# Recommendation tower: embedding lookups, pairwise feature products, and a three-layer MLP

A Trainium2 kernel in raw Bass, and a series of changes to it. Each change is traced through the code, then its result is given.

The kernel handles 512 samples in four tiles of 128. Seven small tables are looked up by one-hot matmuls, with each table split into high and low parts, while the GPSIMD queue gathers rows of the other nineteen tables for the tensor engine to transpose. For every tile the tensor engine forms products of the 27 features per sample, and the scalar and vector engines evacuate, transpose and pack the 351 pairs, which then pass through three matmul layers to one output per sample. The eight PSUM banks have fixed roles: 0 and 1 hold `ps_feat`, 2 to 5 hold the two `ps_gram` buffers (4 and 5 also serve `ps_lookup`), 6 is `ps_zt` and 7 is `ps_mlp`, while tile 2 borrows banks 2 and 3 late in the run. Each engine follows its own hand-ordered queue, and counting semaphores are all that orders one engine against another.

## The inputs

The reference program's inputs, by name, type and shape:

~~~text
r_dense_features: float32 [512, 128]
ids: int32 [512, 26]
tbl_0: float32 [1250, 128]
tbl_1: float32 [12500, 128]
tbl_2: float32 [1000, 128]
tbl_3: float32 [1000, 128]
tbl_4: float32 [1000, 128]
tbl_5: float32 [1250, 128]
tbl_6: float32 [12500, 128]
tbl_7: float32 [125000, 128]
tbl_8: float32 [12500, 128]
tbl_9: float32 [1000, 128]
tbl_10: float32 [1000, 128]
tbl_11: float32 [1250, 128]
tbl_12: float32 [12500, 128]
tbl_13: float32 [12500, 128]
tbl_14: float32 [1250, 128]
tbl_15: float32 [1250, 128]
tbl_16: float32 [1250, 128]
tbl_17: float32 [1000, 128]
tbl_18: float32 [1000, 128]
tbl_19: float32 [1250, 128]
tbl_20: float32 [1000, 128]
tbl_21: float32 [12500, 128]
tbl_22: float32 [1000, 128]
tbl_23: float32 [1250, 128]
tbl_24: float32 [1250, 128]
tbl_25: float32 [1250, 128]
W_top1: float32 [607, 512]
b_top1: float32 [512]
W_top2: float32 [512, 256]
b_top2: float32 [256]
W_top3: float32 [256, 1]
~~~

## The kernel

This version passes the check below.

~~~python
import concourse.bass as bass
from concourse import mybir
from contextlib import ExitStack
P = 128
B, D = 512, 128
TABLES = 26
F = TABLES + 1
TILES = B // P
S, Q = 4, 32
BLOCK = 32
PER_DMA = P // BLOCK
BLOCKS = B // BLOCK
R = P // BLOCK
E = Q // R
ONEHOT = [2, 3, 4, 9, 10, 17, 18]
NOH = len(ONEHOT)
OH_ROWS, OH_CHUNKS = 1000, 8
OH_K = OH_ROWS // OH_CHUNKS
GATHERED = [t for t in range(TABLES) if t not in ONEHOT]
NGA = len(GATHERED)
NWIDE = NGA % PER_DMA
SLOTS = [t + 1 for t in ONEHOT] + [0] + [t + 1 for t in GATHERED]
DENSE_SLOT = NOH
DMAS = NGA // PER_DMA
TILE_DMAS = NWIDE + R * DMAS
WIDE_SLOT = DENSE_SLOT + 1
GATHER_SLOT = WIDE_SLOT + NWIDE
PARTS = [(0, DMAS - 1), (DMAS - 1, DMAS)]
ROW_BUFS, WIDE_BUFS = R, 2
FP = 32
G1 = F - 1
PAIRS = F * (F - 1) // 2
PAIR_CHUNKS = 3
PC = PAIRS // PAIR_CHUNKS
H1, H2 = 512, 256
M1, M2 = H1 // P, H2 // P
QB = 4
BANKS = E // QB
WARM_UP = 20
RAW_BUFS, PART_BUFS = 3, 3
OH_BUFS, OH_BUFS_A = 10, 2
ACT_CHUNK = OH_CHUNKS - 1
HALF = OH_CHUNKS // 2
PACK = 5
STARTS = range(1, F - 1, PACK)
def rectangle(a):
    return [(f, g) for g in range(a, min(a + PACK, F)) for f in range(a)]
def diagonal(n):
    return [(a + i, a + i + n) for a in STARTS for i in range(PACK - n)]
PACKED = {}
ORDER = []
for part, members in ([(("rectangle", a), rectangle(a)) for a in (*STARTS, F - 1)]
                      + [(("diagonal", n), diagonal(n)) for n in range(1, PACK)]):
    PACKED[part] = len(ORDER)
    ORDER += members
assert NOH == R + 3
assert len(ORDER) == len(set(ORDER)) == PAIRS
LATE = 14
def tower(nc, ids_gather, ids_oh, dense, tables, gather_tables, w1_dense, w1_pairs, b1, w2, b2, w3, y):
    f32, f32r, i32 = mybir.dt.float32, mybir.dt.float32r, mybir.dt.int32
    ALU, ACT = mybir.AluOpType, mybir.ActivationFunctionType
    with ExitStack() as ctx:
        def sb(name, shape, dt=f32):
            return ctx.enter_context(nc.sbuf_tensor(name, shape, dt))
        def sem(name):
            return ctx.enter_context(nc.semaphore(name))
        ids_sb = sb("ids_sb", [P, TILES + 1, TILE_DMAS], i32)
        index = sb("index", [P, TILES * TILE_DMAS], i32)
        ids_rep = sb("ids_rep", [P, NOH, B], i32)
        dense_sb = sb("dense_sb", [P, TILES, D])
        wide = sb("wide", [P, WIDE_BUFS, NWIDE, D])
        rows = sb("rows", [P, ROW_BUFS, DMAS, D])
        feat = sb("feat", [P, TILES, Q, S, FP])
        ident = sb("ident", [P, P])
        row_no_i = sb("row_no_i", [P, OH_CHUNKS], i32)
        row_no = sb("row_no", [P, OH_CHUNKS])
        minus_row_no = sb("minus_row_no", [P, 1])
        distance = sb("distance", [P, B])
        raw = sb("raw", [P, RAW_BUFS, OH_CHUNKS, D])
        hi = sb("hi", [P, PART_BUFS, OH_CHUNKS, D], f32r)
        lo = sb("lo", [P, PART_BUFS, OH_CHUNKS, D], f32r)
        onehot = sb("onehot", [P, OH_BUFS, B], f32r)
        onehot_a = sb("onehot_a", [P, OH_BUFS_A, B], f32r)
        gram = sb("gram", [P, 2, Q, G1])
        turned = sb("turned", [P, G1, Q])
        packed = sb("packed", [P, PAIRS])
        pairsT = sb("pairsT", [PC, PAIR_CHUNKS, P])
        wd = sb("wd", [P, 2, H1])
        wds = sb("wds", [P, H1])
        wp = sb("wp", [PC, PAIR_CHUNKS, H1])
        w2_sb = sb("w2_sb", [P, M1, H2])
        w3_sb = sb("w3_sb", [P, M2])
        b1_sb = sb("b1_sb", [P, M1])
        b2_sb = sb("b2_sb", [P, M2])
        h1 = sb("h1", [P, M1, P])
        h2 = sb("h2", [P, M2, P])
        y_sb = sb("y_sb", [1, B])
        BANK = 512
        ps = ctx.enter_context(nc.psum_tensor("ps", [P, 8, BANK], f32))
        ps_feat = [ps[:, 0], ps[:, 1]]
        ps_gram = [ps[:, 2:4], ps[:, 4:6]]
        ps_lookup = [ps[:, 4], ps[:, 5]]
        ps_zt = ps[:, 6]
        ps_mlp = ps[:, 7]
        ps_h2b = [ps_zt if t != TILES - 2 else ps_gram[0][:, 1] for t in range(TILES)]
        ps_y = [ps_mlp if t != TILES - 2 else ps_gram[0][:, 0] for t in range(TILES)]
        ids_landed, ids_oh_landed = sem("ids_landed"), [sem(f"ids_oh_landed{i}") for i in range(NOH)]
        dense_landed, w1_landed, w23_landed = sem("dense_landed"), sem("w1_landed"), sem("w23_landed")
        raw_landed = [[sem(f"raw_landed{i}_{half}") for half in range(2)] for i in range(RAW_BUFS)]
        rows_landed = [[sem(f"rows_landed{h}_{j}") for j in range(len(PARTS))] for h in range(ROW_BUFS)]
        wide_landed = [sem(f"wide_landed{i}") for i in range(WIDE_BUFS)]
        wide_done, wide_out = sem("wide_done"), sem("wide_out")
        index_ready, dense_done, dense_out = sem("index_ready"), sem("dense_done"), sem("dense_out")
        distance_ready, onehot_ready_a = sem("distance_ready"), sem("onehot_ready_a")
        ident_ready, row_no_made, row_no_ready, pad_ready = (sem("ident_ready"), sem("row_no_made"),
                                                             sem("row_no_ready"), sem("pad_ready"))
        hi_ready, lo_ready, onehot_ready, onehot_used, lookup_out = (
            sem("hi_ready"), sem("lo_ready"), sem("onehot_ready"), sem("onehot_used"), sem("lookup_out"))
        feat_done, feat_out = sem("feat_done"), sem("feat_out")
        gram_done, gram_out_v, gram_out_a = sem("gram_done"), sem("gram_out_v"), sem("gram_out_a")
        turned_ready, packed_v, packed_a = sem("turned_ready"), sem("packed_v"), sem("packed_a")
        zt_done, zt_out, wds_ready = sem("zt_done"), sem("zt_out"), sem("wds_ready")
        h1a_done, h1b_done, h1a_out, h1b_out = sem("h1a_done"), sem("h1b_done"), sem("h1a_out"), sem("h1b_out")
        h2a_done, h2b_done, h2a_out, h2b_out = sem("h2a_done"), sem("h2b_done"), sem("h2a_out"), sem("h2b_out")
        y_done, y_out, y_stored = sem("y_done"), sem("y_out"), sem("y_stored")
        def slot_of_all_rows(slot):
            return feat[:, :, :, :, slot].rearrange("d t (r e) s -> d (t r) s e", e=E)
        def pads(t0, t1):
            return feat[:, t0:t1, :, :, F:FP].rearrange("d t q s f -> d (t q s) f")
        def product_block(r, s, banks):
            products = ps_gram[r % 2][:, :, 0:QB * S * G1].rearrange("p k (i s g) -> p k i s g", s=S, g=G1)
            return products[s * Q:(s + 1) * Q, banks, :, s, :]
        def gram_block(t, r, s, banks):
            return gram[s * Q:(s + 1) * Q, t % 2, r * E:(r + 1) * E, :].rearrange(
                "p (k i) g -> p k i g", i=QB)[:, banks]
        def evacuations(t, r):
            if t * R + r == BLOCKS - 1:
                return [slice(k, k + 1) for k in range(BANKS)]
            return [slice(0, BANKS)]
        block = ctx.enter_context(nc.Block())
        @block.gpsimd
        def _(pool):
            pool.iota(row_no_i[:, :], pattern=[[1, OH_CHUNKS]], base=0,
                      channel_multiplier=OH_CHUNKS).then_inc(row_no_made, 1)
            pool.memset(ident[:, :], 0.0).then_inc(ident_ready, 1)
            pool.wait_ge(ident_ready, 1)
            pool.affine_select(out=ident[:, :], in_=ident[:, :], compare_op=ALU.not_equal, fill=1.0, base=0,
                               pattern=[[-1, P]], channel_multiplier=1).then_inc(ident_ready, 1)
            pool.memset(pads(0, TILES // 2), 0.0).then_inc(pad_ready, 1)
            pool.wait_ge(index_ready, 1)
            def gather(out, t, n):
                return pool.indirect_dma_start(
                    out=out, out_offset=None, in_=gather_tables,
                    in_offset=bass.IndirectOffsetOnAxis(ap=index[:, t * TILE_DMAS + n:t * TILE_DMAS + n + 1], axis=0))
            def gather_tile(t):
                if t >= WIDE_BUFS:
                    pool.wait_ge(wide_done, t - WIDE_BUFS + 1)
                for m in range(NWIDE):
                    gather(wide[:, t % WIDE_BUFS, m, :], t, m).then_inc(wide_landed[t % WIDE_BUFS], 16)
                for slot in range(R):
                    if t:
                        pool.wait_ge(feat_done, (t - 1) * R * len(PARTS) + (slot + 1) * len(PARTS))
                    for j, (a, b) in enumerate(PARTS):
                        for m in range(a, b):
                            gather(rows[:, slot, m, :], t, NWIDE + slot * DMAS + m).then_inc(rows_landed[slot][j], 16)
            for t in range(TILES):
                gather_tile(t)
        @block.sync
        def _(sp):
            sp.dma_start(ids_sb[:, :, :], ids_gather).then_inc(ids_landed, 16)
            def load_ids(i):
                sp.dma_start(ids_rep[:, i, :], ids_oh[i, :].partition_broadcast(P)).then_inc(ids_oh_landed[i], 16)
            def load_table(i):
                src = tables[ONEHOT[i]].rearrange("(p c) d -> p c d", c=OH_CHUNKS)
                for half in range(2):
                    c = half * HALF
                    for a, b in ((0, 112), (112, OH_K)):
                        sp.dma_start(raw[a:b, i % RAW_BUFS, c:c + HALF],
                                     src[a:b, c:c + HALF]).then_inc(raw_landed[i % RAW_BUFS][half], 16)
            load_ids(0)
            load_table(0)
            load_ids(1)
            load_table(1)
            load_ids(2)
            sp.dma_start(dense_sb[:, :, :], dense.rearrange("(t p) d -> p t d", p=P)).then_inc(dense_landed, 16)
            load_table(2)
            for i in range(RAW_BUFS, NOH):
                load_ids(i)
            for i in range(RAW_BUFS, NOH):
                sp.wait_ge(lo_ready, 2 * (i - RAW_BUFS + 1))
                load_table(i)
            sp.dma_start(wd[:, :, :], w1_dense.rearrange("(k p) n -> p k n", p=P)).then_inc(w1_landed, 16)
            sp.dma_start(wp[:, :, :], w1_pairs.rearrange("(k p) n -> p k n", p=PC)).then_inc(w1_landed, 16)
            sp.dma_start(b1_sb[:, :], b1).then_inc(w1_landed, 16)
            sp.dma_start(w2_sb[:, :, :], w2.rearrange("(k p) n -> p k n", p=P)).then_inc(w23_landed, 16)
            sp.dma_start(w3_sb[:, :], w3).then_inc(w23_landed, 16)
            sp.dma_start(b2_sb[:, :], b2).then_inc(w23_landed, 16)
            sp.wait_ge(y_out, TILES)
            sp.dma_start(y.rearrange("b o -> o b"), y_sb[:, :]).then_inc(y_stored, 16)
            sp.wait_ge(y_stored, 16)
        @block.scalar
        def _(act):
            def high_part(i):
                if i >= PART_BUFS:
                    act.wait_ge(onehot_used, OH_CHUNKS * (i - PART_BUFS + 1))
                for half in range(2):
                    c = half * HALF
                    act.wait_ge(raw_landed[i % RAW_BUFS][half], 32 * (i // RAW_BUFS + 1))
                    nc.scalar.activation(hi[0:OH_K, i % PART_BUFS, c:c + HALF], raw[0:OH_K, i % RAW_BUFS, c:c + HALF],
                                         ACT.Copy).then_inc(hi_ready, 1)
            def lookup_evacuate(i):
                act.wait_ge(onehot_used, OH_CHUNKS * (i + 1))
                for a, b in ((0, R), (R, BLOCKS)) if i == NOH - 1 else ((0, BLOCKS),):
                    nc.scalar.activation(
                        slot_of_all_rows(i)[:, a:b],
                        ps_lookup[i % 2][:, a * BLOCK:b * BLOCK].rearrange("d (k s e) -> d k s e", s=S, e=E),
                        ACT.Copy).then_inc(lookup_out, 1)
            def dense_evacuate():
                act.wait_ge(dense_done, 1)
                nc.scalar.activation(
                    slot_of_all_rows(DENSE_SLOT),
                    ps_zt[:, :].rearrange("d (k s e) -> d k s e", s=S, e=E), ACT.Copy).then_inc(dense_out, 1)
            def one_hot(i):
                if i == 0:
                    act.wait_ge(row_no_ready, 2)
                act.wait_ge(ids_oh_landed[i], 16)
                if i >= OH_BUFS_A:
                    act.wait_ge(onehot_used, OH_CHUNKS * (i - OH_BUFS_A + 1))
                if i:
                    act.wait_ge(onehot_ready_a, i)
                nc.scalar.activation(distance[0:OH_K, :], ids_rep[0:OH_K, i], ACT.Abs,
                                     bias=minus_row_no[0:OH_K, :]).then_inc(distance_ready, 1)
                act.wait_ge(distance_ready, i + 1)
                nc.scalar.activation(onehot_a[0:OH_K, i % OH_BUFS_A], distance[0:OH_K, :], ACT.Relu, bias=1.0,
                                     scale=-1.0).then_inc(onehot_ready_a, 1)
            def wide_evacuate(t):
                act.wait_ge(wide_done, t + 1)
                for m in range(NWIDE):
                    last = nc.scalar.activation(
                        slot_of_all_rows(WIDE_SLOT + m)[:, t * R:(t + 1) * R],
                        ps_feat[0][:, m * P:(m + 1) * P].rearrange("d (r s e) -> d r s e", s=S, e=E), ACT.Copy)
                last.then_inc(wide_out, 1)
            def feat_evacuate(k):
                t, r = divmod(k, R)
                for j, (a, b) in enumerate(PARTS):
                    act.wait_ge(feat_done, k * len(PARTS) + j + 1)
                    first = GATHER_SLOT + a * PER_DMA
                    nc.scalar.activation(
                        feat[:, t, r * E:(r + 1) * E, :, first:first + (b - a) * PER_DMA].rearrange("d e s f -> d f s e"),
                        ps_feat[j][:, 0:(b - a) * P].rearrange("d (f s e) -> d f s e", s=S, e=E),
                        ACT.Copy).then_inc(feat_out, 1)
            def gram_evacuate(t, r):
                if t >= 2:
                    act.wait_ge(turned_ready, 2 * (t - 1))
                for banks in evacuations(t, r):
                    act.wait_ge(gram_done, (t * R + r) * BANKS + banks.stop)
                    for s in range(S // 2):
                        last = nc.scalar.activation(gram_block(t, r, s, banks), product_block(r, s, banks), ACT.Copy)
                last.then_inc(gram_out_a, 1)
            def pack(t, starts, last):
                for a in starts:
                    n = min(PACK, F - a)
                    at = PACKED["rectangle", a]
                    step = nc.scalar.activation(packed[:, at:at + n * a].rearrange("p (g f) -> p g f", f=a),
                                                turned[:, a - 1:a - 1 + n, 0:a], ACT.Copy)
                if last:
                    step.then_inc(packed_a, 1)
            def pack_tile(t):
                act.wait_ge(turned_ready, 2 * t + 1)
                if t:
                    act.wait_ge(zt_done, t)
                pack(t, [a for a in (*STARTS, F - 1) if a >= LATE], False)
                act.wait_ge(turned_ready, 2 * t + 2)
                pack(t, [a for a in STARTS if a < LATE], True)
            def h1_first_half(t):
                act.wait_ge(h1a_done, t + 1)
                if t == 0:
                    act.wait_ge(w1_landed, 48)
                for m in range(M1 // 2):
                    last = nc.scalar.activation(h1[:, m, :], ps_mlp[:, m * P:(m + 1) * P], ACT.Relu,
                                                bias=b1_sb[:, m:m + 1])
                last.then_inc(h1a_out, 1)
            def h2_first_half(t):
                act.wait_ge(h2a_done, t + 1)
                if t == 0:
                    act.wait_ge(w23_landed, 48)
                nc.scalar.activation(h2[:, 0, :], ps_mlp[:, 0:P], ACT.Relu, bias=b2_sb[:, 0:1]).then_inc(h2a_out, 1)
            high_part(0)
            one_hot(0)
            high_part(1)
            for i in range(NOH):
                if i + 1 < NOH:
                    one_hot(i + 1)
                if i + 2 < NOH:
                    high_part(i + 2)
                lookup_evacuate(i)
                if i == 0:
                    dense_evacuate()
                elif i == 1:
                    wide_evacuate(0)
                elif i != NOH - 2:
                    feat_evacuate(min(i - 2, R - 1))
            gram_evacuate(0, 0)
            wide_evacuate(1)
            gram_evacuate(0, 1)
            feat_evacuate(R)
            gram_evacuate(0, 2)
            feat_evacuate(R + 1)
            gram_evacuate(0, 3)
            pack_tile(0)
            gram_evacuate(1, 0)
            gram_evacuate(1, 1)
            feat_evacuate(R + 2)
            h1_first_half(0)
            feat_evacuate(R + 3)
            h2_first_half(0)
            wide_evacuate(2)
            gram_evacuate(1, 2)
            feat_evacuate(2 * R)
            gram_evacuate(1, 3)
            feat_evacuate(2 * R + 1)
            pack_tile(1)
            gram_evacuate(2, 0)
            gram_evacuate(2, 1)
            feat_evacuate(2 * R + 2)
            h1_first_half(1)
            feat_evacuate(2 * R + 3)
            h2_first_half(1)
            wide_evacuate(3)
            gram_evacuate(2, 2)
            feat_evacuate(3 * R)
            gram_evacuate(2, 3)
            pack_tile(2)
            feat_evacuate(3 * R + 1)
            gram_evacuate(3, 0)
            gram_evacuate(3, 1)
            h1_first_half(2)
            feat_evacuate(3 * R + 2)
            feat_evacuate(3 * R + 3)
            gram_evacuate(3, 2)
            gram_evacuate(3, 3)
            t = TILES - 1
            pack_tile(t)
            h2_first_half(2)
            h1_first_half(t)
            h2_first_half(t)
        @block.vector
        def _(dve):
            def low_part(i, half):
                dve.wait_ge(hi_ready, 2 * i + half + 1)
                if i >= PART_BUFS:
                    dve.wait_ge(onehot_used, OH_CHUNKS * (i - PART_BUFS + 1))
                c = half * HALF
                nc.vector.tensor_tensor(lo[0:OH_K, i % PART_BUFS, c:c + HALF], raw[0:OH_K, i % RAW_BUFS, c:c + HALF],
                                        hi[0:OH_K, i % PART_BUFS, c:c + HALF].bitcast(f32),
                                        ALU.subtract).then_inc(lo_ready, 1)
            def one_hots(i, c0, c1):
                if c0 == 0:
                    dve.wait_ge(ids_oh_landed[i], 16)
                for c in range(c0, c1):
                    n = i * ACT_CHUNK + c
                    if n >= OH_BUFS:
                        old_i, old_c = divmod(n - OH_BUFS, ACT_CHUNK)
                        dve.wait_ge(onehot_used, old_i * OH_CHUNKS + old_c + 1)
                    nc.vector.tensor_scalar(onehot[0:OH_K, n % OH_BUFS], ids_rep[0:OH_K, i],
                                            row_no[0:OH_K, c:c + 1], None, ALU.is_equal).then_inc(onehot_ready, 1)
            def gram_evacuate(t, r):
                for banks in evacuations(t, r):
                    dve.wait_ge(gram_done, (t * R + r) * BANKS + banks.stop)
                    for s in range(S // 2, S):
                        last = nc.vector.tensor_copy(gram_block(t, r, s, banks), product_block(r, s, banks))
                last.then_inc(gram_out_v, 1)
            def turn(t):
                dve.wait_ge(gram_out_v, (t + 1) * R)
                dve.wait_ge(gram_out_a, (t + 1) * R)
                if t:
                    dve.wait_ge(packed_a, t)
                    dve.wait_ge(packed_v, t)
                for a, b in ((LATE, F), (1, LATE)):
                    nc.vector.transpose(turned[:, a - 1:b - 1, :], gram[:, t % 2, :, a - 1:b - 1]
                                        .rearrange("p q g -> p g q")).then_inc(turned_ready, 1)
            def pack_diagonals(t):
                dve.wait_ge(turned_ready, 2 * t + 2)
                if t:
                    dve.wait_ge(zt_done, t)
                for n in range(1, PACK):
                    at, k = PACKED["diagonal", n], PACK - n
                    last = nc.vector.tensor_copy(
                        packed[:, at:at + k * len(STARTS)].rearrange("p (k i) -> p k i", i=k),
                        bass.AP(tensor=turned, offset=n * Q + 1,
                                ap=[[G1 * Q, P], [PACK * (Q + 1), len(STARTS)], [Q + 1, k]]))
                last.then_inc(packed_v, 1)
            def zt_evacuate(t):
                dve.wait_ge(zt_done, t + 1)
                for a, b in ((0, 1), (1, PAIR_CHUNKS)):
                    nc.vector.tensor_copy(pairsT[:, a:b, :], ps_zt[0:PC, a * P:b * P]
                                          .rearrange("p (c b) -> p c b", b=P)).then_inc(zt_out, 1)
            def h1_second_half(t):
                dve.wait_ge(h1b_done, t + 1)
                for m in range(M1 // 2, M1):
                    k = m - M1 // 2
                    nc.vector.tensor_scalar(h1[:, m, :], ps_zt[:, k * P:(k + 1) * P], b1_sb[:, m:m + 1], 0.0,
                                            ALU.add, ALU.max).then_inc(h1b_out, 1)
            def h2_second_half(t):
                dve.wait_ge(h2b_done, t + 1)
                if t == 0:
                    dve.wait_ge(w23_landed, 48)
                nc.vector.tensor_scalar(h2[:, 1, :], ps_h2b[t][:, 0:P], b2_sb[:, 1:2], 0.0,
                                        ALU.add, ALU.max).then_inc(h2b_out, 1)
            def y_evacuate(t):
                dve.wait_ge(y_done, t + 1)
                nc.vector.tensor_copy(y_sb[0:1, t * P:(t + 1) * P].rearrange("o (r s e) -> o s r e", r=R, s=S),
                                      ps_y[t][0:1, 0:P].rearrange("o (s r e) -> o s r e", s=S, r=R)).then_inc(y_out, 1)
            dve.wait_ge(row_no_made, 1)
            nc.vector.tensor_copy(row_no[:, :], row_no_i[:, :]).then_inc(row_no_ready, 1)
            dve.wait_ge(row_no_ready, 1)
            nc.vector.tensor_scalar(minus_row_no[:, :], row_no[:, ACT_CHUNK:ACT_CHUNK + 1], -1.0, None,
                                    ALU.mult).then_inc(row_no_ready, 1)
            nc.vector.memset(pads(TILES // 2, TILES), 0.0).then_inc(pad_ready, 1)
            dve.wait_ge(ids_landed, 16)
            nc.vector.tensor_tensor(index[:, :].rearrange("p (t m) -> p t m", m=TILE_DMAS), ids_sb[:, 0:TILES, :],
                                    ids_sb[:, TILES:TILES + 1, :].to_broadcast([P, TILES, TILE_DMAS]),
                                    ALU.add).then_inc(index_ready, 1)
            one_hots(0, 0, 3)
            low_part(0, 0)
            one_hots(0, 3, HALF)
            low_part(0, 1)
            one_hots(0, HALF, ACT_CHUNK)
            for i in range(1, NOH):
                one_hots(i, 0, 1)
                low_part(i, 0)
                one_hots(i, 1, HALF)
                low_part(i, 1)
                one_hots(i, HALF, ACT_CHUNK)
            dve.wait_ge(w1_landed, 48)
            nc.vector.tensor_tensor(wds[:, :], wd[:, 0, :], wd[:, 1, :], ALU.add).then_inc(wds_ready, 1)
            for r in range(R):
                gram_evacuate(0, r)
            for t in range(1, TILES - 1):
                turn(t - 1)
                pack_diagonals(t - 1)
                gram_evacuate(t, 0)
                gram_evacuate(t, 1)
                zt_evacuate(t - 1)
                h1_second_half(t - 1)
                h2_second_half(t - 1)
                gram_evacuate(t, 2)
                if t == 1:
                    y_evacuate(0)
                gram_evacuate(t, 3)
            turn(2)
            pack_diagonals(2)
            gram_evacuate(3, 0)
            y_evacuate(1)
            zt_evacuate(2)
            gram_evacuate(3, 1)
            h1_second_half(2)
            gram_evacuate(3, 2)
            gram_evacuate(3, 3)
            turn(3)
            pack_diagonals(3)
            h2_second_half(2)
            zt_evacuate(3)
            y_evacuate(2)
            h1_second_half(TILES - 1)
            h2_second_half(TILES - 1)
            y_evacuate(TILES - 1)
        @block.tensor
        def _(pe):
            def lookup(i):
                if i >= 2:
                    pe.wait_ge(lookup_out, i - 1)
                for c in range(OH_CHUNKS):
                    if c % HALF == 0:
                        pe.wait_ge(hi_ready, 2 * i + c // HALF + 1)
                    if c == ACT_CHUNK:
                        pe.wait_ge(onehot_ready_a, i + 1)
                        matrix = onehot_a[0:OH_K, i % OH_BUFS_A]
                    else:
                        pe.wait_ge(onehot_ready, i * ACT_CHUNK + c + 1)
                        matrix = onehot[0:OH_K, (i * ACT_CHUNK + c) % OH_BUFS]
                    nc.tensor.matmul(ps_lookup[i % 2][:, :], hi[0:OH_K, i % PART_BUFS, c], matrix,
                                     start=(c == 0), stop=False)
                    if c % HALF == 0:
                        pe.wait_ge(lo_ready, 2 * i + c // HALF + 1)
                    last = nc.tensor.matmul(ps_lookup[i % 2][:, :], lo[0:OH_K, i % PART_BUFS, c], matrix,
                                            start=False, stop=(c == OH_CHUNKS - 1))
                    last.then_inc(onehot_used, 1)
            def dense_transpose():
                pe.wait_ge(dense_landed, 16)
                for t in range(TILES):
                    last = nc.tensor.transpose(ps_zt[:, t * P:(t + 1) * P], dense_sb[:, t, :], ident[:, :])
                last.then_inc(dense_done, 1)
            def wide_transpose(t):
                if t:
                    pe.wait_ge(feat_out, (t * R - 1) * len(PARTS) + 1)
                pe.wait_ge(wide_landed[t % WIDE_BUFS], 16 * NWIDE * (t // WIDE_BUFS + 1))
                for m in range(NWIDE):
                    last = nc.tensor.transpose(ps_feat[0][:, m * P:(m + 1) * P], wide[:, t % WIDE_BUFS, m, :],
                                               ident[:, :])
                last.then_inc(wide_done, 1)
            def feat_transpose(k):
                slot, use = k % ROW_BUFS, k // ROW_BUFS
                for j, (a, b) in enumerate(PARTS):
                    if j == 0 and slot == 0:
                        pe.wait_ge(wide_out, use + 1)
                    elif k:
                        pe.wait_ge(feat_out, (k - 1) * len(PARTS) + j + 1)
                    pe.wait_ge(rows_landed[slot][j], 16 * (b - a) * (use + 1))
                    for m in range(a, b):
                        last = nc.tensor.transpose(ps_feat[j][:, (m - a) * P:(m - a + 1) * P], rows[:, slot, m, :],
                                                   ident[:, :])
                    last.then_inc(feat_done, 1)
            def gram_products(t, r, banks=range(BANKS)):
                pe.wait_ge(feat_out, (t * R + r + 1) * len(PARTS))
                if t * R + r >= 2:
                    pe.wait_ge(gram_out_v, t * R + r - 1)
                    pe.wait_ge(gram_out_a, t * R + r - 1)
                for e in range(E):
                    q = r * E + e
                    bank, i = divmod(e, QB)
                    if bank not in banks:
                        continue
                    last = nc.tensor.matmul(ps_gram[r % 2][:, bank, i * S * G1:(i + 1) * S * G1],
                                            feat[:, t, q].rearrange("d s f -> d (s f)"), feat[:, t, q, :, 1:F],
                                            start=True, stop=True)
                    if i == QB - 1:
                        last.then_inc(gram_done, 1)
            def zt_transpose(t):
                pe.wait_ge(packed_v, t + 1)
                pe.wait_ge(packed_a, t + 1)
                if t == TILES - 1:
                    pe.wait_ge(h1b_out, t * M1 // 2)
                elif t:
                    pe.wait_ge(h2b_out, t)
                for c in range(PAIR_CHUNKS):
                    last = nc.tensor.transpose(ps_zt[0:PC, c * P:(c + 1) * P], packed[:, c * PC:(c + 1) * PC],
                                               ident[:, :])
                last.then_inc(zt_done, 1)
            def layer1(t, halves=(0, 1)):
                if 0 in halves:
                    layer1_waits(t)
                dense_t = feat[:, t, :, :, DENSE_SLOT].rearrange("d q s -> d s q")
                for m in range(M1):
                    half, k = divmod(m, M1 // 2)
                    if half not in halves:
                        continue
                    out = (ps_mlp, ps_zt)[half][:, k * P:(k + 1) * P]
                    nc.tensor.matmul(out, wds[:, m * P:(m + 1) * P], dense_t, start=True, stop=False)
                    for c in range(PAIR_CHUNKS):
                        if m == 0 and c < 2:
                            pe.wait_ge(zt_out, 2 * t + c + 1)
                        last = nc.tensor.matmul(out, wp[:, c, m * P:(m + 1) * P], pairsT[:, c, :],
                                                start=False, stop=(c == PAIR_CHUNKS - 1))
                    if k == M1 // 2 - 1:
                        last.then_inc((h1a_done, h1b_done)[half], 1)
            def layer1_waits(t):
                if t == 0:
                    pe.wait_ge(wds_ready, 1)
                    pe.wait_ge(w1_landed, 48)
                if t == TILES - 1:
                    pe.wait_ge(h2a_out, t)
                elif t:
                    pe.wait_ge(y_out, t)
            def layer2(t):
                if t == 0:
                    pe.wait_ge(w23_landed, 48)
                pe.wait_ge(h1a_out, t + 1)
                if t == TILES - 2:
                    pe.wait_ge(gram_out_v, BLOCKS - 1)
                    pe.wait_ge(gram_out_a, BLOCKS - 1)
                for m in range(M2):
                    for c in range(M1):
                        if m == 0 and c >= M1 // 2:
                            pe.wait_ge(h1b_out, t * M1 // 2 + c - M1 // 2 + 1)
                        last = nc.tensor.matmul((ps_mlp, ps_h2b[t])[m][:, 0:P], w2_sb[:, c, m * P:(m + 1) * P], h1[:, c, :],
                                                start=(c == 0), stop=(c == M1 - 1))
                    last.then_inc((h2a_done, h2b_done)[m], 1)
            def layer3(t):
                for c in range(M2):
                    pe.wait_ge((h2a_out, h2b_out)[c], t + 1)
                    last = nc.tensor.matmul(ps_y[t][0:1, 0:P], w3_sb[:, c:c + 1], h2[:, c, :],
                                            start=(c == 0), stop=(c == M2 - 1))
                last.then_inc(y_done, 1)
            def warm_up():
                for k in range(WARM_UP):
                    nc.tensor.matmul(ps_zt[:, 0:P], ident[:, :], ident[:, :], start=True, stop=True)
            pe.wait_ge(ident_ready, 2)
            warm_up()
            for i in range(NOH):
                lookup(i)
                if i == 0:
                    dense_transpose()
                elif i == 1:
                    wide_transpose(0)
                elif i != NOH - 2:
                    feat_transpose(min(i - 2, R - 1))
            pe.wait_ge(pad_ready, 2)
            pe.wait_ge(dense_out, 1)
            pe.wait_ge(lookup_out, NOH)
            gram_products(0, 0)
            wide_transpose(1)
            pe.wait_ge(lookup_out, NOH + 1)
            gram_products(0, 1)
            feat_transpose(R)
            gram_products(0, 2)
            feat_transpose(R + 1)
            gram_products(0, 3)
            gram_products(1, 0)
            gram_products(1, 1)
            zt_transpose(0)
            feat_transpose(R + 2)
            layer1(0)
            feat_transpose(R + 3)
            layer2(0)
            wide_transpose(2)
            gram_products(1, 2)
            feat_transpose(2 * R)
            layer3(0)
            gram_products(1, 3)
            feat_transpose(2 * R + 1)
            gram_products(2, 0)
            gram_products(2, 1)
            zt_transpose(1)
            feat_transpose(2 * R + 2)
            layer1(1)
            feat_transpose(2 * R + 3)
            layer2(1)
            wide_transpose(3)
            gram_products(2, 2)
            feat_transpose(3 * R)
            gram_products(2, 3)
            gram_products(3, 0)
            feat_transpose(3 * R + 1)
            layer3(1)
            zt_transpose(2)
            gram_products(3, 1)
            layer1(2, halves=[0])
            feat_transpose(3 * R + 2)
            layer1(2, halves=[1])
            gram_products(3, 2, banks=[0])
            feat_transpose(3 * R + 3)
            gram_products(3, 2, banks=[1])
            gram_products(3, 3)
            layer2(2)
            t = TILES - 1
            zt_transpose(t)
            layer3(2)
            layer1(t)
            layer2(t)
            layer3(t)
def kernel(**inputs):
    import numpy as _np
    import concourse.bacc as _bacc
    from concourse import mybir as _mybir
    from concourse.bass_utils import run_bass_kernel_spmd as _run
    nc = _bacc.Bacc("TRN2", target_bir_lowering=False, num_devices=1)
    ids = _np.asarray(inputs["ids"])
    w1 = _np.asarray(inputs["W_top1"])
    reference_pair = {}
    for f in range(F):
        for g in range(f + 1, F):
            reference_pair[f, g] = len(reference_pair)
    order = [D + reference_pair[min(SLOTS[f], SLOTS[g]), max(SLOTS[f], SLOTS[g])] for f, g in ORDER]
    by_tile = ids[:, GATHERED].reshape(TILES, P, NGA)
    wide = by_tile[:, :, :NWIDE].transpose(1, 0, 2)
    blocks = (by_tile[:, :, NWIDE:].reshape(TILES, R, BLOCK, DMAS, PER_DMA).transpose(4, 2, 0, 1, 3)
              .reshape(P, TILES, R * DMAS))
    starts = _np.cumsum([0] + [inputs[f"tbl_{i}"].shape[0] for i in GATHERED[:-1]]).astype(_np.int32)
    starts_wide = _np.tile(starts[:NWIDE], (P, 1))
    starts_blocks = _np.tile(_np.repeat(starts[NWIDE:].reshape(DMAS, PER_DMA).T, BLOCK, axis=0), (1, R))
    laid = {
        "ids_gather": _np.concatenate([
            _np.concatenate([wide, blocks], axis=2),
            _np.concatenate([starts_wide, starts_blocks], axis=1)[:, None, :]], axis=1),
        "gather_tables": _np.concatenate([_np.asarray(inputs[f"tbl_{i}"]) for i in GATHERED], axis=0),
        "ids_oh": ids[:, ONEHOT].T,
        "dense": inputs["r_dense_features"],
        **{f"tbl_{i}": inputs[f"tbl_{i}"] for i in ONEHOT},
        "w1_dense": _np.concatenate([w1[0:D], w1[D + PAIRS:]], axis=0),
        "w1_pairs": w1[order],
        "b1": _np.asarray(inputs["b_top1"]).reshape(M1, P).T,
        "w2": inputs["W_top2"],
        "b2": _np.asarray(inputs["b_top2"]).reshape(M2, P).T,
        "w3": _np.asarray(inputs["W_top3"]).reshape(M2, P).T,
    }
    arrays, args = {}, {}
    for name, a in laid.items():
        a = _np.ascontiguousarray(a)
        arrays[f"in_{name}"] = a
        args[name] = nc.dram_tensor(f"in_{name}", a.shape, _mybir.dt.from_np(a.dtype), kind="ExternalInput").ap()
    args["tables"] = {i: args.pop(f"tbl_{i}") for i in ONEHOT}
    out = nc.dram_tensor("y", (B, 1), _mybir.dt.float32, kind="ExternalOutput").ap()
    tower(nc, y=out, **args)
    r = _run(nc, [arrays], core_ids=[0])
    return r.results[0]["y"]
~~~

## The check

Each version is built for the chip and then run in the instruction-level simulator with its race detector on. The run must end, and the outputs must be finite and agree with the reference within bounds. A version can fail by a data race (a PSUM bank conflict among them), a semaphore race, a deadlock, NaN or inf, wrong values, a read of memory that it has not written, or a refusal by the build. The simulator fills memory that was never written with NaN and refuses most reads of bytes that still belong to an earlier tile.

## Change 1, to the kernel above

~~~diff
--- before.py
+++ after.py
@@ -577,8 +577,9 @@
                                                 start=(c == 0), stop=(c == M1 - 1))
                     last.then_inc((h2a_done, h2b_done)[m], 1)
             def layer3(t):
+                pe.wait_ge(h2a_out, t + 1)
+                pe.wait_ge(h2b_out, t + 1)
                 for c in range(M2):
-                    pe.wait_ge((h2a_out, h2b_out)[c], t + 1)
                     last = nc.tensor.matmul(ps_y[t][0:1, 0:P], w3_sb[:, c:c + 1], h2[:, c, :],
                                             start=(c == 0), stop=(c == M2 - 1))
                 last.then_inc(y_done, 1)
@@ -600,7 +601,6 @@
             pe.wait_ge(lookup_out, NOH)
             gram_products(0, 0)
             wide_transpose(1)
-            pe.wait_ge(lookup_out, NOH + 1)
             gram_products(0, 1)
             feat_transpose(R)
             gram_products(0, 2)
~~~

The change moves both of layer3's waits ahead of its loop and drops the tensor engine's wait for lookup_out at NOH + 1 before gram_products(0, 1). Two things are to be checked: whether lookup_evacuate(NOH - 1) has finished reading ps_lookup[0] before gram_products(0, 1) writes ps_gram[1], and whether layer3's earlier wait on h2b_out can always be met by work already issued.

`lookup_evacuate(6)` reads `ps_lookup[0]`, bank 4, in two activations, so `lookup_out` ends at 8. `pe.wait_ge(lookup_out, NOH)` covers only the first, columns 0:128. Before `gram_products(0, 1)` writes banks 4 and 5, the tensor queue passes `wide_transpose(1)`, whose `pe.wait_ge(feat_out, (t * R - 1) * len(PARTS) + 1)` asks for 7. The seventh increment is the first activation of `feat_evacuate(3)`, issued after both activations of `lookup_evacuate(6)`. The Trainium skill's PSUM page states that the ScalarE queue is strict FIFO, so count 7 means that bank 4 has been read.

`h2b_out` reaches t + 1 in `h2_second_half(t)`, which awaits `h2b_done` from `layer2(t)`, ahead of `layer3(t)` on the tensor queue. The vector queue reaches `y_evacuate(t)` only after `h2_second_half(t)`. In the most delayed case, t = 2, `turn(3)` and `pack_diagonals(3)` come first; they need `gram_products(3, 3)` and `zt_done` at 3, both issued earlier. The matmul now delayed, c = 0, increments nothing, since `last.then_inc(y_done, 1)` follows the loop. No circle forms.

Verdict: it passes the check.

Result: the version passed the check.

## Change 2, on top of change 1

~~~diff
--- before.py
+++ after.py
@@ -102,7 +102,6 @@
         ps_lookup = [ps[:, 4], ps[:, 5]]
         ps_zt = ps[:, 6]
         ps_mlp = ps[:, 7]
-        ps_h2b = [ps_zt if t != TILES - 2 else ps_gram[0][:, 1] for t in range(TILES)]
         ps_y = [ps_mlp if t != TILES - 2 else ps_gram[0][:, 0] for t in range(TILES)]
         ids_landed, ids_oh_landed = sem("ids_landed"), [sem(f"ids_oh_landed{i}") for i in range(NOH)]
         dense_landed, w1_landed, w23_landed = sem("dense_landed"), sem("w1_landed"), sem("w23_landed")
@@ -405,7 +404,7 @@
                 dve.wait_ge(h2b_done, t + 1)
                 if t == 0:
                     dve.wait_ge(w23_landed, 48)
-                nc.vector.tensor_scalar(h2[:, 1, :], ps_h2b[t][:, 0:P], b2_sb[:, 1:2], 0.0,
+                nc.vector.tensor_scalar(h2[:, 1, :], ps_zt[:, 0:P], b2_sb[:, 1:2], 0.0,
                                         ALU.add, ALU.max).then_inc(h2b_out, 1)
             def y_evacuate(t):
                 dve.wait_ge(y_done, t + 1)
@@ -511,7 +510,7 @@
                         last = nc.tensor.transpose(ps_feat[j][:, (m - a) * P:(m - a + 1) * P], rows[:, slot, m, :],
                                                    ident[:, :])
                     last.then_inc(feat_done, 1)
-            def gram_products(t, r, banks=range(BANKS)):
+            def gram_products(t, r):
                 pe.wait_ge(feat_out, (t * R + r + 1) * len(PARTS))
                 if t * R + r >= 2:
                     pe.wait_ge(gram_out_v, t * R + r - 1)
@@ -519,8 +518,6 @@
                 for e in range(E):
                     q = r * E + e
                     bank, i = divmod(e, QB)
-                    if bank not in banks:
-                        continue
                     last = nc.tensor.matmul(ps_gram[r % 2][:, bank, i * S * G1:(i + 1) * S * G1],
                                             feat[:, t, q].rearrange("d s f -> d (s f)"), feat[:, t, q, :, 1:F],
                                             start=True, stop=True)
@@ -529,22 +526,23 @@
             def zt_transpose(t):
                 pe.wait_ge(packed_v, t + 1)
                 pe.wait_ge(packed_a, t + 1)
-                if t == TILES - 1:
-                    pe.wait_ge(h1b_out, t * M1 // 2)
-                elif t:
+                if t:
                     pe.wait_ge(h2b_out, t)
                 for c in range(PAIR_CHUNKS):
                     last = nc.tensor.transpose(ps_zt[0:PC, c * P:(c + 1) * P], packed[:, c * PC:(c + 1) * PC],
                                                ident[:, :])
                 last.then_inc(zt_done, 1)
-            def layer1(t, halves=(0, 1)):
-                if 0 in halves:
-                    layer1_waits(t)
+            def layer1(t):
+                if t == 0:
+                    pe.wait_ge(wds_ready, 1)
+                    pe.wait_ge(w1_landed, 48)
+                if t == TILES - 1:
+                    pe.wait_ge(h2a_out, t)
+                elif t:
+                    pe.wait_ge(y_out, t)
                 dense_t = feat[:, t, :, :, DENSE_SLOT].rearrange("d q s -> d s q")
                 for m in range(M1):
                     half, k = divmod(m, M1 // 2)
-                    if half not in halves:
-                        continue
                     out = (ps_mlp, ps_zt)[half][:, k * P:(k + 1) * P]
                     nc.tensor.matmul(out, wds[:, m * P:(m + 1) * P], dense_t, start=True, stop=False)
                     for c in range(PAIR_CHUNKS):
@@ -554,26 +552,15 @@
                                                 start=False, stop=(c == PAIR_CHUNKS - 1))
                     if k == M1 // 2 - 1:
                         last.then_inc((h1a_done, h1b_done)[half], 1)
-            def layer1_waits(t):
-                if t == 0:
-                    pe.wait_ge(wds_ready, 1)
-                    pe.wait_ge(w1_landed, 48)
-                if t == TILES - 1:
-                    pe.wait_ge(h2a_out, t)
-                elif t:
-                    pe.wait_ge(y_out, t)
             def layer2(t):
                 if t == 0:
                     pe.wait_ge(w23_landed, 48)
                 pe.wait_ge(h1a_out, t + 1)
-                if t == TILES - 2:
-                    pe.wait_ge(gram_out_v, BLOCKS - 1)
-                    pe.wait_ge(gram_out_a, BLOCKS - 1)
                 for m in range(M2):
                     for c in range(M1):
                         if m == 0 and c >= M1 // 2:
                             pe.wait_ge(h1b_out, t * M1 // 2 + c - M1 // 2 + 1)
-                        last = nc.tensor.matmul((ps_mlp, ps_h2b[t])[m][:, 0:P], w2_sb[:, c, m * P:(m + 1) * P], h1[:, c, :],
+                        last = nc.tensor.matmul((ps_mlp, ps_zt)[m][:, 0:P], w2_sb[:, c, m * P:(m + 1) * P], h1[:, c, :],
                                                 start=(c == 0), stop=(c == M1 - 1))
                     last.then_inc((h2a_done, h2b_done)[m], 1)
             def layer3(t):
@@ -617,8 +604,8 @@
             gram_products(1, 2)
             feat_transpose(2 * R)
             layer3(0)
+            feat_transpose(2 * R + 1)
             gram_products(1, 3)
-            feat_transpose(2 * R + 1)
             gram_products(2, 0)
             gram_products(2, 1)
             zt_transpose(1)
@@ -635,12 +622,10 @@
             layer3(1)
             zt_transpose(2)
             gram_products(3, 1)
-            layer1(2, halves=[0])
+            layer1(2)
             feat_transpose(3 * R + 2)
-            layer1(2, halves=[1])
-            gram_products(3, 2, banks=[0])
+            gram_products(3, 2)
             feat_transpose(3 * R + 3)
-            gram_products(3, 2, banks=[1])
             gram_products(3, 3)
             layer2(2)
             t = TILES - 1
~~~

The change puts every second-half layer2 output in ps_zt, drops layer2's gram_out waits, unsplits layer1(2) and gram_products(3, 2), and moves feat_transpose(2 * R + 1) earlier. Two things are to be checked: whether gram_evacuate(3, 2) has read ps_gram[0] on both engines before layer3(2) writes ps_y[2], and whether each reader of ps_zt finishes before layer2(2) and zt_transpose(3) overwrite it.

`ps_y[2]` is bank 2 of `ps_gram[0]`. `layer3(2)` waits for 3 on `h2a_out` and `h2b_out` before its first matmul. The scalar queue holds `h2_first_half(2)` behind `gram_evacuate(3, 2)`; the vector queue holds `h2_second_half(2)` behind its own `gram_evacuate(3, 2)` and behind `turn(3)`, which awaits 16 on `gram_out_v` and `gram_out_a`. Both queues are strict FIFO, so all reads of bank 2 are over.

`ps_zt` is bank 6. `layer1(2)` awaits `zt_out` 5 and 6, both copies of `zt_evacuate(2)`, inside m = 0, before its second half writes there. `layer2(2)` awaits `h1b_out` 5 and 6, both reads of `h1_second_half(2)`, before m = 1 writes there. `zt_transpose(3)` awaits `h2b_out` 3, the read by `h2_second_half(2)`. The vector work up to that read needs `gram_products(3, 3)`, `zt_done` 3 and `h2b_done` 3, all issued earlier.

`feat_transpose(2 * R + 1)` awaits `feat_out` 17 and 18 from `feat_evacuate(2 * R)`, which precedes `gram_evacuate(1, 3)` on the scalar queue.

Verdict: it passes the check.

Result: the version passed the check.

## Change 3, on top of change 2

~~~diff
--- before.py
+++ after.py
@@ -102,6 +102,7 @@
         ps_lookup = [ps[:, 4], ps[:, 5]]
         ps_zt = ps[:, 6]
         ps_mlp = ps[:, 7]
+        ps_h2b = [ps_zt if t != TILES - 2 else ps_gram[0][:, 1] for t in range(TILES)]
         ps_y = [ps_mlp if t != TILES - 2 else ps_gram[0][:, 0] for t in range(TILES)]
         ids_landed, ids_oh_landed = sem("ids_landed"), [sem(f"ids_oh_landed{i}") for i in range(NOH)]
         dense_landed, w1_landed, w23_landed = sem("dense_landed"), sem("w1_landed"), sem("w23_landed")
@@ -209,11 +210,9 @@
                                          ACT.Copy).then_inc(hi_ready, 1)
             def lookup_evacuate(i):
                 act.wait_ge(onehot_used, OH_CHUNKS * (i + 1))
-                for a, b in ((0, R), (R, BLOCKS)) if i == NOH - 1 else ((0, BLOCKS),):
-                    nc.scalar.activation(
-                        slot_of_all_rows(i)[:, a:b],
-                        ps_lookup[i % 2][:, a * BLOCK:b * BLOCK].rearrange("d (k s e) -> d k s e", s=S, e=E),
-                        ACT.Copy).then_inc(lookup_out, 1)
+                nc.scalar.activation(
+                    slot_of_all_rows(i),
+                    ps_lookup[i % 2][:, :].rearrange("d (k s e) -> d k s e", s=S, e=E), ACT.Copy).then_inc(lookup_out, 1)
             def dense_evacuate():
                 act.wait_ge(dense_done, 1)
                 nc.scalar.activation(
@@ -316,8 +315,8 @@
             wide_evacuate(2)
             gram_evacuate(1, 2)
             feat_evacuate(2 * R)
+            feat_evacuate(2 * R + 1)
             gram_evacuate(1, 3)
-            feat_evacuate(2 * R + 1)
             pack_tile(1)
             gram_evacuate(2, 0)
             gram_evacuate(2, 1)
~~~

The change defines ps_h2b again, makes lookup_evacuate(NOH - 1) a single activation with one increment, and moves feat_evacuate(2 * R + 1) ahead of gram_evacuate(1, 3). Two things are to be checked: whether every wait on lookup_out is reachable and sufficient with NOH increments in all, and whether feat_evacuate(2 * R + 1) waits only for tensor work that does not need gram_evacuate(1, 3) first.

`lookup_evacuate` now adds one to `lookup_out` for each of seven tables, 7 in all. `lookup(i)` awaits `i - 1`, at most 5, which names `lookup_evacuate(i - 2)`, the last reader of `ps_lookup[i % 2]`. The other wait, `pe.wait_ge(lookup_out, NOH)`, asks for 7; the version it starts from has none for 8. Count 7 now means that the single activation has read all 512 columns of bank 4 and written slot 6 for every tile. That covers the writes of `gram_products(0, 1)` to bank 4 and the later reads of `feat`.

`feat_evacuate(2 * R + 1)` awaits `feat_done` 19 and 20 from `feat_transpose(2 * R + 1)`. In the version it starts from, the tensor queue issues that transpose after `layer3(0)` and before `gram_products(1, 3)`. It awaits `feat_out` 17 and 18, from `feat_evacuate(2 * R)`, still ahead on the scalar queue. `layer3(0)` needs `h2_first_half(0)` and `h2_second_half(0)`, both queued before `gram_evacuate(1, 2)`. Nothing there needs `gram_evacuate(1, 3)`. The redefined `ps_h2b` has no user.

Verdict: it passes the check.

Result: the version passed the check.

## Change 4, to the kernel above

~~~diff
--- before.py
+++ after.py
@@ -566,9 +566,6 @@
                 if t == 0:
                     pe.wait_ge(w23_landed, 48)
                 pe.wait_ge(h1a_out, t + 1)
-                if t == TILES - 2:
-                    pe.wait_ge(gram_out_v, BLOCKS - 1)
-                    pe.wait_ge(gram_out_a, BLOCKS - 1)
                 for m in range(M2):
                     for c in range(M1):
                         if m == 0 and c >= M1 // 2:
~~~

The change removes the waits on gram_out_v and gram_out_a that layer2 makes for tile TILES - 2. Two things are to be checked: whether both engines' gram_evacuate(3, 2) reads of ps_gram[0] are complete before layer2(2) writes ps_h2b[2], and whether they are complete before layer3(2) writes ps_y[2].

`ps_h2b[2]` is `ps_gram[0][:, 1]`, bank 3, and `gram_evacuate(3, 2)` reads banks 2 and 3 on both engines. `layer2(2)` now awaits only `h1a_out` 3 and `h1b_out` 5 and 6. The scalar queue issues `h1_first_half(2)` before `gram_evacuate(3, 2)`, and the vector queue issues `h1_second_half(2)` before it. Just ahead of `layer2(2)`, `gram_products(3, 3)` awaits `feat_out` 32, the second activation of `feat_evacuate(15)`, and 14 on both gram counts, which is `gram_evacuate(3, 1)`. The next scalar instruction after `feat_evacuate(15)` is the s = 0 copy of `gram_evacuate(3, 2)`, on partitions 0-31.

Nothing therefore orders that read, or the vector engine's, before the m = 1 matmul writes all 128 partitions of bank 3. The Trainium skill's PSUM page states that such a meeting in one bank and quadrant is a hardware error.

`layer3(2)` writes bank 2 after `zt_transpose(3)`, whose `packed_v` 4 follows `turn(3)` and its waits for 16 on both gram counts. Bank 2 holds; bank 3 is a race.

Verdict: it fails with a data race.

Result: the version failed with a data race.

~~~text
PsumBankConflict: PSUM bank conflict (core 0): PE WRITE(ps) and the earlier Activation READ(ps) both use PSUM bank 3, partitions 0-31, and nothing orders them: the earlier instruction is Activation instruction #136 and engine PE is only synchronized with Activation instructions through #135. Two engines may not access one 2048-byte PSUM bank within the same 32-partition quadrant at the same time, reads included and whether or not their bytes overlap (here partitions 0-31 on Activation and 0-127 on PE): the bank is one single-ported RAM per partition and the hardware does not arbitrate. On trn2 the NEFF runs to completion and NRT reports TRAINIUM_NC_ERROR_TYPE_PSUM_COLLISION (NRT_EXEC_COMPLETED_WITH_ERR, code 1004), a colliding read can return corrupted data and a colliding Activation or DVE write is mostly dropped; measured for every pairing of a PE write, an Activation read or write and a DVE read or write in one block, clean across quadrants and across banks. Order the two with a semaphore wait, or put them on different banks. (neuron-cc's scheduler fences such pairs, in a pass concourse does not run; Tile serializes the accesses to each PSUM bank.)
[cut]
~~~

## Change 5, to the kernel above

~~~diff
--- before.py
+++ after.py
@@ -519,8 +519,6 @@
                 for e in range(E):
                     q = r * E + e
                     bank, i = divmod(e, QB)
-                    if bank not in banks:
-                        continue
                     last = nc.tensor.matmul(ps_gram[r % 2][:, bank, i * S * G1:(i + 1) * S * G1],
                                             feat[:, t, q].rearrange("d s f -> d (s f)"), feat[:, t, q, :, 1:F],
                                             start=True, stop=True)
@@ -529,9 +527,7 @@
             def zt_transpose(t):
                 pe.wait_ge(packed_v, t + 1)
                 pe.wait_ge(packed_a, t + 1)
-                if t == TILES - 1:
-                    pe.wait_ge(h1b_out, t * M1 // 2)
-                elif t:
+                if t:
                     pe.wait_ge(h2b_out, t)
                 for c in range(PAIR_CHUNKS):
                     last = nc.tensor.transpose(ps_zt[0:PC, c * P:(c + 1) * P], packed[:, c * PC:(c + 1) * PC],
~~~

The change drops the bank filter inside gram_products, whose banks argument and callers stay, and makes zt_transpose wait on h2b_out for every tile after the first. Two things are to be checked: whether each gram_done count that gram_evacuate awaits means its products in ps_gram are final, and whether zt_transpose(3)'s wait on h2b_out can be met before any work that depends on that transpose.

Two calls remain for the block, `gram_products(3, 2, banks=[0])` and `gram_products(3, 2, banks=[1])`, with `feat_transpose(3 * R + 3)` between. Without the filter each runs all eight matmuls and adds 2 to `gram_done`: the first takes it from 28 to 30, the second to 32. The vector `gram_evacuate(3, 2)` awaits 30, so it may read banks 2 and 3 once the first call ends. The second call's own waits, `feat_out` 30 and 13 on the gram counts, were already met by the first, so it rewrites bank 2 with no regard to that evacuation. The s = 2 copy reads partitions 64-95 of a bank the tensor engine may be writing. The rewritten values are equal, but the Trainium skill's PSUM page makes the overlap itself a collision.

The surplus also meets the counts 31 and 32 that `gram_evacuate(3, 3)` awaits before its products exist, but that read stands later on the vector queue.

`zt_transpose(3)` awaits `h2b_out` 3. `h2_second_half(2)` needs `layer2(2)` and `zt_done` 3, both issued earlier, so this wait is met.

Verdict: it fails with a data race.

Result: the version failed with a data race.

~~~text
PsumBankConflict: PSUM bank conflict (core 0): DVE READ(ps) and the earlier PE WRITE(ps) both use PSUM bank 2, partitions 64-95, and nothing orders them: the earlier instruction is PE instruction #413 and engine DVE is only synchronized with PE instructions through #405. Two engines may not access one 2048-byte PSUM bank within the same 32-partition quadrant at the same time, reads included and whether or not their bytes overlap (here partitions 0-127 on PE and 64-95 on DVE): the bank is one single-ported RAM per partition and the hardware does not arbitrate. On trn2 the NEFF runs to completion and NRT reports TRAINIUM_NC_ERROR_TYPE_PSUM_COLLISION (NRT_EXEC_COMPLETED_WITH_ERR, code 1004), a colliding read can return corrupted data and a colliding Activation or DVE write is mostly dropped; measured for every pairing of a PE write, an Activation read or write and a DVE read or write in one block, clean across quadrants and across banks. Order the two with a semaphore wait, or put them on different banks. (neuron-cc's scheduler fences such pairs, in a pass concourse does not run; Tile serializes the accesses to each PSUM bank.)
[cut]
~~~

## Change 6, to the kernel above

~~~diff
--- before.py
+++ after.py
@@ -566,14 +566,11 @@
                 if t == 0:
                     pe.wait_ge(w23_landed, 48)
                 pe.wait_ge(h1a_out, t + 1)
-                if t == TILES - 2:
-                    pe.wait_ge(gram_out_v, BLOCKS - 1)
-                    pe.wait_ge(gram_out_a, BLOCKS - 1)
                 for m in range(M2):
                     for c in range(M1):
                         if m == 0 and c >= M1 // 2:
                             pe.wait_ge(h1b_out, t * M1 // 2 + c - M1 // 2 + 1)
-                        last = nc.tensor.matmul((ps_mlp, ps_h2b[t])[m][:, 0:P], w2_sb[:, c, m * P:(m + 1) * P], h1[:, c, :],
+                        last = nc.tensor.matmul((ps_mlp, ps_zt)[m][:, 0:P], w2_sb[:, c, m * P:(m + 1) * P], h1[:, c, :],
                                                 start=(c == 0), stop=(c == M1 - 1))
                     last.then_inc((h2a_done, h2b_done)[m], 1)
             def layer3(t):
~~~

The change removes layer2's waits on gram_out_v and gram_out_a and sends its second-half output to ps_zt for every tile. Two things are to be checked: whether h2_second_half(2) reads the PSUM bank that layer2(2) writes, and whether zt_transpose(3) overwrites ps_zt only after layer2(2)'s second-half output has been consumed.

`layer2(2)` with m = 1 now writes `ps_zt`, bank 6. `h2_second_half(2)` still reads `ps_h2b[t][:, 0:P]`, and the list gives `ps_gram[0][:, 1]`, bank 3, for t = 2. That bank was last written by `gram_products(3, 2, banks=[1])`. The vector queue is past `turn(3)` by then, which awaits 16 on both gram counts, and `h2b_done` 3 orders it after the tensor writes. The read is thus ordered and finite, but it takes feature products of tile 3 in place of layer-two sums of tile 2.

`zt_transpose(3)` follows `layer2(2)` on the tensor queue and awaits `h1b_out` 6, not `h2b_out`. It overwrites columns 0:128 of `ps_zt` on 117 partitions with nothing having read the sums there. Both writers are the tensor engine, whose matmuls complete in program order, so no race arises.

`h2[:, 1, :]` for tile 2 becomes the products plus `b2_sb[:, 1:2]`, rectified. `layer3(2)` adds it into `ps_y[2]`, and rows 256 to 383 of `y` come out wrong.

Verdict: it gives wrong values.

Result: the version gave wrong values.

~~~text
output 0 (512, 1): relative error 2.836e+00 (under 2e-2 is asked for); farthest at (340, 0): -13.598114967346191 for 0.2150220274925232
~~~
